# A change to a kernel

A Trainium2 kernel in raw Bass. Each change is traced through the code before it is run; then its result is given, and at the end why.

## The inputs

From the reference program:

~~~python
kernel_name = 'mk_xattn_ffn_d1_seqx_r8_b7a7e5'
~~~

The reference program's inputs, by name, type and shape:

~~~text
x: float32 [4, 256, 256]
ctx_1024: float32 [4, 256, 128]
L0_xattn_in_proj_w: float32 [256, 128]
L0_xattn_conv_w: float32 [256, 1, 4]
L0_xattn_conv_b: float32 [256]
L0_xattn_x_proj_w: float32 [40, 256]
L0_xattn_dt_proj_w: float32 [256, 8]
L0_xattn_dt_proj_b: float32 [256]
L0_xattn_A_log: float32 [256, 16]
L0_xattn_D: float32 [256]
L0_ffn_w1: float32 [1024, 256]
L0_ffn_b1: float32 [1024]
L0_ffn_ln_g: float32 [1024]
L0_ffn_ln_b: float32 [1024]
L0_ffn_w2: float32 [256, 1024]
L0_ffn_b2: float32 [256]
~~~

## The kernel

This version passes the check below. Parts that the changes do not touch are left out, as marked.

~~~python
from contextlib import ExitStack
import concourse.bass as bass
from concourse import mybir
F32 = mybir.dt.float32
BF16 = mybir.dt.bfloat16
I32 = mybir.dt.int32
ACT = mybir.ActivationFunctionType
ALU = mybir.AluOpType
AX = mybir.AxisListType
P = 128
NB, L, D = 4, 256, 256
DM = 128
NS, R, TAPS = 16, 8, 4
HID = 1024
HALVES = D // P
SG = 4
GROUPS = NS // SG
UPB = HALVES * GROUPS
UNITS = NB * UPB
UW = SG * L
RING = 4
TPB = L // P
TILES = NB * TPB
KB = HID // P
HSLOTS = 4
EPS = 1e-5
LEVELS = 127.0
ROUND = 12582912.0
SMALL_E = 2.0 ** -8
C_CONV, C_CB, C_DTB, C_D, C_A = 0, TAPS, TAPS + 1, TAPS + 2, TAPS + 3
CH = C_A + NS
XM = 2 * NS + R
def schedule():
    vec, act, pool, pe = {}, {}, {}, {}
    def put(table, at, *work):
        table.setdefault(at, []).append(work)
    for b in range(1, NB):
        a = UPB * (b - 1)
        put(pe, a, "xdbl", b)
        put(act, a, "copy_xd", b)
        put(pe, a + 1, "dtraw", b)
        put(act, a + 1, "dt_bias", b)
        put(vec, a + 1, "dt_neg", b)
        put(act, a + 2, "dt_exp", b)
        put(pool, a + 2, "dt_series", b)
        put(vec, a + 3, "dt_mask", b)
        put(vec, a + 3, "dt_sum", b)
    for b in (2, 3):
        put(act, b - 1, "copy_xs", b)
        put(vec, b, "conv", b)
    put(act, 4, "silu_u", 2)
    put(act, 4, "silu_u", 3)
    put(act, 5, "weights", 0)
    put(act, 6, "weights", 1)
    put(vec, 6, "weights", 0)
    put(vec, 7, "weights", 1)
    for b in range(NB):
# ... lines 58 to 60 left out
            put(pe, e + 1, "turn_y", 2 * b + h)
            put(vec, e + 2, "x1", 2 * b + h)
        e = UPB * (b + 1)
        put(vec, e + 2, "ln1", b)
        put(pool, e + 2, "root1", b)
        put(vec, e + 3, "quant1", b)
        put(pool, e + 3, "add_b2", b)
        put(pe, e + 3, "turn_q1", b)
        put(act, e + 3, "copy_q1", b)
        for i in range(TPB):
            t = TPB * b + i
            put(pe, e + 4, "mm1", t)
            put(act, e + 5, "silu", t)
            put(vec, e + 6 + i, "bn2", t)
            put(pool, e + 6 + i, "root2a", t)
            put(act, e + 7 + i, "norm", t)
            put(vec, e + 7 + i, "gain", t)
            put(pool, e + 7 + i, "shift", t)
            put(vec, e + 8 + i, "amax2", t)
            put(act, e + 8 + i, "square", t)
            put(pool, e + 9 + i, "root2b", t)
            put(vec, e + 9 + i, "scales2", t)
            put(act, e + 9 + i, "scale2", t)
            put(pool, e + 10 + i, "quant2", t)
            put(pe, e + 10 + i, "turn_q2", t)
            put(act, e + 10 + i, "copy_q2", t)
            put(pe, e + 11 + i, "mm2", t)
            put(vec, e + 12 + i, "res", t)
        for i in range(TPB):
            put(act, e + 5, "gelu", TPB * b + i)
    for works in vec.values():
        works.sort(key=lambda w: w[0] != "gate")
    return vec, act, pool, pe, UNITS + 16
def mixer_ffn(nc, x, ctxT, inwT, xprojT, dtpT, chan, w1T, w2T, rows, ident, spread, out):
    vec_at, act_at, pool_at, pe_at, END = schedule()
    with ExitStack() as ctx:
        def sb(name, shape, dt=F32):
            return ctx.enter_context(nc.sbuf_tensor(name, shape, dt))
        def sem(name):
            return ctx.enter_context(nc.semaphore(name))
        x_nat = sb("x_nat", [P, HALVES, NB, D])
        siluz = sb("siluz", [P, HALVES, NB, L])
        ctx_sb = sb("ctx_sb", [P, NB * L])
# ... lines 104 to 106 left out
        chan_sb = sb("chan_sb", [P, HALVES, CH])
        id_f = sb("id_f", [P, P])
        id_b = sb("id_b", [P, P], BF16)
        ones = sb("ones", [P, P])
        xs = sb("xs", [P, HALVES, L])
        cv = sb("cv", [P, HALVES, NB, L])
        u = cv
        dt = sb("dt", [P, HALVES, NB, L])
# ... lines 115 to 123 left out
        w1q = sb("w1q", [P, HALVES, HID], BF16)
        w2q = sb("w2q", [P, KB, D], BF16)
        rows_sb = sb("rows_sb", [P, 3 * HID + D])
        w_raw = sb("w_raw", [P, 2, 2048])
# ... lines 128 to 135 left out
        res = sb("res", [P, 2, D])
        stats = sb("stats", [P, 8 + 2 + 4, 6])
        zmv = sb("zmv", [P, HALVES * NB, 2])
        zr = sb("zr", [P, 4, HALVES * NB])
# ... lines 140 to 145 left out
        wabs = sb("wabs", [P, 2])
        wmean = sb("wmean", [P, 2, 2])
        m_half = sb("m_half", [P, 8])
        ps = ctx.enter_context(nc.psum_tensor("ps", [P, 8 * 512], F32))
        def bank(n, k=1):
            return ps[:, n * 512:(n + k) * 512]
        yacc = bank(0)[:, 0:L]
        head = bank(1)
        mm2, yT = bank(2)[:, 0:D], bank(2)[:, D:2 * D]
        tq = bank(3).bitcast(BF16)
        mm1 = [bank(4, 2), bank(6, 2)]
        xin = [bank(1), bank(7), bank(4), bank(5)]
        in_ctx, in_inw, in_chan, in_x, in_proj, in_dtp, in_id, in_w1, in_w2, in_rows = (
            sem("in_" + n) for n in ("ctx", "inw", "chan", "x", "proj", "dtp", "id", "w1", "w2", "rows"))
        spread_out = sem("spread_out")
        bc_in = [sem(f"bc_in{g}") for g in range(GROUPS)]
        out_done = [sem("out_done_even"), sem("out_done_odd")]
        consts_set, zeros_set, id_cast = sem("consts_set"), sem("zeros_set"), sem("id_cast")
        z_stats, z_aggr, z_small, z_ready = sem("z_stats"), sem("z_aggr"), sem("z_small"), sem("z_ready")
        expA_done, negA_ready = sem("expA_done"), sem("negA_ready")
        wabs_done, wsum_ready, wmean_step = sem("wabs_done"), sem("wsum_ready"), sem("wmean_step")
        w_scaled, w_clip = sem("w_scaled"), sem("w_clip")
        xin_ready, xs_copied, conv_step, u_ready = sem("xin_ready"), sem("xs_copied"), sem("conv_step"), sem("u_ready")
        xdbl_ready, xd_copied, dtraw_ready = sem("xdbl_ready"), sem("xd_copied"), sem("dtraw_ready")
        dt_v, dt_negd, dt_e, dt_ln = sem("dt_v"), sem("dt_negd"), sem("dt_e"), sem("dt_ln")
        dt_ser, dt_step, dt_cp = sem("dt_ser"), sem("dt_step"), sem("dt_cp")
# ... lines 172 to 184 left out
        def where(k):
            return k // UPB, k // GROUPS % HALVES, k % GROUPS
        block = ctx.enter_context(nc.Block())
        @block.sync
        def _(sp):
            sp.dma_start(ctx_sb[:, :], ctxT).then_inc(in_ctx, 16)
            sp.dma_start(chan_sb[:, :, :], chan).then_inc(in_chan, 16)
            for h in range(HALVES):
                sp.dma_start(x_nat[:, h], x[:, h * P:(h + 1) * P, :].rearrange("b p d -> p b d")).then_inc(in_x, 16)
            sp.dma_start(w_raw[:, 0].rearrange("p (k n) -> p k n", k=HALVES),
                         w1T.rearrange("(k p) n -> p k n", p=P)).then_inc(in_w1, 16)
            sp.dma_start(w_raw[:, 1].rearrange("p (k n) -> p k n", k=KB),
                         w2T.rearrange("(k p) n -> p k n", p=P)).then_inc(in_w2, 16)
            def store(t):
                sp.wait_ge(res_done, t + 1)
                sp.dma_start(out[t // TPB, t % TPB * P:(t % TPB + 1) * P, :], res[:, t % 2, :])\
                    .then_inc(out_done[t % 2], 16)
            for b in range(NB):
                sp.wait_ge(xd_copied, b + 1)
                sp.dma_start(spread[b], xd[0:2 * NS, b, :]).then_inc(spread_out, 16)
                sp.wait_ge(spread_out, 16 * (b + 1))
                for g in range(GROUPS):
                    if b:
                        last = UPB * b - GROUPS + g
                        sp.wait_ge(dbu_done, last + 1)
                        sp.wait_ge(prod_done, last + 1)
                    sp.dma_start(bc[:, g].rearrange("p a s l -> p (a s l)"),
                                 spread[b, 2 * SG * g:2 * SG * (g + 1), :].rearrange("s l -> (s l)").partition_broadcast(P))\
                        .then_inc(bc_in[g], 16)
                if b == 0:
                    sp.dma_start(rows_sb[:, :], rows.partition_broadcast(P)).then_inc(in_rows, 16)
                if b >= 2:
                    for i in range(TPB):
                        store(TPB * (b - 2) + i)
            for t in range(TPB * (NB - 2), TILES):
                store(t)
            for s in out_done:
                sp.wait_ge(s, 16 * TILES // 2)
        @block.tensor
        def _(pe):
            turned, made = [0], [0]
            pe.wait_ge(in_ctx, 16)
            pe.wait_ge(in_inw, 16)
            for b in range(NB):
                for h in range(HALVES):
                    mm = nc.tensor.matmul(xin[b][:, h * L:(h + 1) * L], inw_sb[:, h * P:(h + 1) * P],
                                          ctx_sb[:, b * L:(b + 1) * L], start=True, stop=True)
                mm.then_inc(xin_ready, 1)
            def xdbl(b):
                if b == 0:
                    pe.wait_ge(in_proj, 16)
                    pe.wait_ge(xs_copied, 1)
                else:
                    pe.wait_ge(dt_v, HALVES * b)
                pe.wait_ge(u_ready, b + 1)
                for h in range(HALVES):
                    mm = nc.tensor.matmul(head[0:XM, 0:L], xproj_sb[:, h, :], u[:, h, b, :], start=h == 0, stop=h == 1)
                mm.then_inc(xdbl_ready, 1)
            def dtraw(b):
                if b == 0:
                    pe.wait_ge(in_dtp, 16)
                pe.wait_ge(xd_copied, b + 1)
                for h in range(HALVES):
                    mm = nc.tensor.matmul(head[:, h * L:(h + 1) * L], dtp_sb[2 * NS:XM, h * P:(h + 1) * P],
                                          xd[2 * NS:XM, b, :], start=True, stop=True)
                mm.then_inc(dtraw_ready, 1)
            def sum_states(k):
                b, h, ng = where(k)
                if ng == 0 and k:
                    pe.wait_ge(gate_step, 2 * (k // GROUPS) - 1)
                pe.wait_ge(prod_done, k + 1)
                for i in range(SG):
                    mm = nc.tensor.matmul(yacc, id_f[:, :], st[:, k % RING, i * L:(i + 1) * L],
                                          start=ng == 0 and i == 0, stop=ng == GROUPS - 1 and i == SG - 1)
                mm.then_inc(summed, 1)
            def turn_y(g):
                pe.wait_ge(gate_step, 2 * g + 2)
                if g:
                    pe.wait_ge(x1_half, g)
                if made[0]:
                    pe.wait_ge(res_done, made[0])
                for i in range(TPB):
                    mm = nc.tensor.transpose(yT[:, i * P:(i + 1) * P], yg[:, g % 2, i * P:(i + 1) * P], id_f[:, :])
                mm.then_inc(y_turned, 1)
                turned[0] = g + 1
            def turn_q1(b):
                pe.wait_ge(q1_done, b + 1)
                if b == 0:
# ... lines 273 to 281 left out
            def do_mm1(t):
# ... lines 283 to 285 left out
                if t == 0:
                    pe.wait_ge(in_rows, 16)
                    pe.wait_ge(w_clip, 4)
                    pe.wait_ge(xs_copied, NB)
                if b:
                    pe.wait_ge(silu_done, t - 1)
                for n in range(2):
# ... lines 293 to 296 left out
                mm.then_inc(mm1_done, 1)
            def turn_q2(t):
                pe.wait_ge(q2_done, t + 1)
                pe.wait_ge(q1T_done, made_q1[0])
# ... lines 301 to 313 left out
                mm.then_inc(mm2_done, 1)
                made[0] = t + 1
            made_q1, made_q2 = [0], [0]
            work = {"xdbl": xdbl, "dtraw": dtraw, "turn_y": turn_y, "turn_q1": turn_q1, "mm1": do_mm1,
                    "turn_q2": turn_q2, "mm2": do_mm2}
            xdbl(0)
            dtraw(0)
            pe.wait_ge(in_id, 16)
            pe.wait_ge(wabs_done, 2)
            pe.wait_ge(consts_set, 1)
            nc.tensor.matmul(bank(6)[:, 0:2], ones[:, :], wabs[:, :], start=True, stop=True).then_inc(wsum_ready, 1)
            for k in range(END):
                if 0 <= k - 1 < UNITS:
                    sum_states(k - 1)
# ... lines 328 to 330 left out
        def _(act):
            act.dma_start(inw_sb[:, :], inwT).then_inc(in_inw, 16)
            act.dma_start(xproj_sb[:, :, :], xprojT).then_inc(in_proj, 16)
            act.dma_start(dtp_sb[2 * NS:XM, :], dtpT).then_inc(in_dtp, 16)
            act.dma_start(id_f[:, :], ident).then_inc(in_id, 16)
            def copy_xs(b):
                act.wait_ge(xin_ready, b + 1)
                if b:
                    act.wait_ge(conv_step, 2 * TAPS * b)
                nc.scalar.activation(xs[:, :, :].rearrange("p h l -> p (h l)"), xin[b], ACT.Copy).then_inc(xs_copied, 1)
            def silu_u(b):
                act.wait_ge(conv_step, 2 * TAPS * (b + 1))
                nc.scalar.activation(u[:, :, b, :], cv[:, :, b, :], ACT.Silu).then_inc(u_ready, 1)
            def copy_xd(b):
                act.wait_ge(xdbl_ready, b + 1)
                nc.scalar.activation(xd[:, b, :], head[0:XM, 0:L], ACT.Copy).then_inc(xd_copied, 1)
            def dt_bias(b):
                act.wait_ge(dtraw_ready, b + 1)
                if b:
                    act.wait_ge(dt_step, 3 * b)
                for h in range(HALVES):
                    nc.scalar.activation(sp_v[:, h, :], head[:, h * L:(h + 1) * L], ACT.Identity,
                                         bias=chan_sb[:, h, C_DTB:C_DTB + 1]).then_inc(dt_v, 1)
            def dt_exp(b):
                act.wait_ge(dt_negd, b + 1)
                nc.scalar.activation(sp_e[:, :, :], sp_e[:, :, :], ACT.Exp).then_inc(dt_e, 1)
                act.wait_ge(dt_e, b + 1)
                nc.scalar.activation(sp_ln[:, :, :], sp_e[:, :, :], ACT.Ln, bias=1.0).then_inc(dt_ln, 1)
            def exps(k):
                b, h, ng = where(k)
                if k == 0:
                    act.wait_ge(negA_ready, 1)
                    act.wait_ge(zeros_set, 1)
                act.wait_ge(dt_step, 3 * b + 2)
                if k >= RING:
                    act.wait_ge(scanned, k - RING + 1)
                for i in range(SG):
                    n = SG * ng + i
                    e = nc.scalar.activation(dA[:, k % RING, i * L + 1:(i + 1) * L], dt[:, h, b, 1:L], ACT.Exp,
                                             scale=negA[:, h, n:n + 1])
                e.then_inc(exp_done, 1)
            def scale_weights(i):
                act.wait_ge(wmean_step, 3)
                nc.scalar.activation(w_raw[:, i], w_raw[:, i], ACT.Identity, bias=ROUND,
                                     scale=wmean[:, i, 1:2]).then_inc(w_scaled, 1)
            def copy_q1(b):
                act.wait_ge(q1_turned, b + 1)
                if b:
                    act.wait_ge(mm1_done, TPB * b)
                nc.scalar.activation(q1T[:, :, :, :].rearrange("p t h n -> p (t h n)"), tq[:, 0:TPB * HALVES * P],
                                     ACT.Copy).then_inc(q1T_done, 1)
            def silu(t):
                i = t % TPB
                act.wait_ge(mm1_done, t + 1)
                if t == 0:
                    act.wait_ge(w_clip, 4)
                if t >= HSLOTS:
                    act.wait_ge(q2_done, t - HSLOTS + 1)
                nc.scalar.activation(hid[:, t % HSLOTS], mm1[i], ACT.Silu, scale=sm1[:, 4, i:i + 1]).then_inc(silu_done, 1)
            def gelu(t):
                act.wait_ge(silu_done, t + 1)
                nc.scalar.activation(hid[:, t % HSLOTS], hid[:, t % HSLOTS], ACT.Gelu).then_inc(gelu_done, 1)
            def norm(t):
                act.wait_ge(root2a_step, 3 * t + 3)
                nc.scalar.activation(hid[:, t % HSLOTS], hid[:, t % HSLOTS], ACT.Identity, bias=sm2[:, t % 2, 2:3],
                                     scale=sm2[:, t % 2, 1:2]).then_inc(norm_done, 1)
            def square(t):
                act.wait_ge(shifted, t + 1)
                if t:
                    act.wait_ge(sq_done, t)
                if t >= 2:
                    act.wait_ge(root2b_step, 2 * (t - 2) + 1)
                nc.scalar.activation(junk[:, :], hid[:, t % HSLOTS], ACT.Square,
                                     accum_out=sm2[:, t % 2, 3:4]).then_inc(sq_done, 1)
            def scale2(t):
                act.wait_ge(sc2_step, 6 * t + 3)
                act.wait_ge(amax2_done, t + 1)
                nc.scalar.activation(hid[:, t % HSLOTS], hid[:, t % HSLOTS], ACT.Identity, bias=ROUND,
                                     scale=sm2[:, t % 2, 8:9]).then_inc(w_done, 1)
            def copy_q2(t):
                act.wait_ge(q2_turned, t + 1)
                if t >= 2:
                    act.wait_ge(mm2_done, t - 1)
                nc.scalar.activation(q2T[:, t % 2].rearrange("p k n -> p (k n)"), tq, ACT.Copy).then_inc(q2T_done, 1)
            work = {"copy_xs": copy_xs, "silu_u": silu_u, "copy_xd": copy_xd, "dt_bias": dt_bias, "dt_exp": dt_exp,
                    "weights": scale_weights, "copy_q1": copy_q1, "silu": silu, "gelu": gelu, "norm": norm,
                    "square": square, "scale2": scale2, "copy_q2": copy_q2}
            def silu_z(b):
                act.wait_ge(z_small, 4)
                for h in range(HALVES):
                    j = h * NB + b
                    nc.scalar.activation(siluz[:, h, b, :], x_nat[:, h, b, :], ACT.Silu,
                                         bias=zr[:, 3, j:j + 1], scale=zr[:, 1, j:j + 1]).then_inc(z_ready, 1)
            copy_xs(0)
            silu_u(0)
            copy_xs(1)
            copy_xd(0)
            silu_u(1)
            dt_bias(0)
            silu_z(0)
            silu_z(1)
            silu_z(2)
            silu_z(3)
            nc.scalar.preload_act_table_set("natural_log_exp_and_others")
            act.wait_ge(in_chan, 16)
            nc.scalar.activation(negA[:, :, :], chan_sb[:, :, C_A:CH], ACT.Exp).then_inc(expA_done, 1)
            dt_exp(0)
            exps(0)
            exps(1)
            exps(2)
            for i, s in enumerate((in_w1, in_w2)):
                act.wait_ge(s, 16)
                nc.scalar.activation((w1q if i == 0 else w2q)[:, :, :].rearrange("p k n -> p (k n)"), w_raw[:, i],
                                     ACT.Abs, accum_out=wabs[:, i:i + 1]).then_inc(wabs_done, 1)
            for k in range(END):
                if k + 3 < UNITS:
                    exps(k + 3)
# ... lines 448 to 450 left out
        def _(pool):
            ts, tt = nc.gpsimd.tensor_scalar, nc.gpsimd.tensor_tensor
            nc.gpsimd.memset(ones[:, :], 1.0)
            nc.gpsimd.memset(dA[:, :, :].rearrange("p r (s l) -> p (r s) l", l=L)[:, :, 0:1], 0.0).then_inc(zeros_set, 1)
            nc.gpsimd.memset(m_half[:, :], -0.5).then_inc(consts_set, 1)
            pool.wait_ge(z_aggr, HALVES * NB)
            pool.wait_ge(consts_set, 1)
            ts(zr[:, 0, :], zmv[:, :, 1], EPS, None, ALU.add).then_inc(z_small, 1)
            pool.wait_ge(z_small, 1)
            tt(zr[:, 1, :], zr[:, 0, :], m_half[:, :], ALU.pow).then_inc(z_small, 1)
            pool.wait_ge(z_small, 2)
            tt(zr[:, 2, :], zr[:, 1, :], zmv[:, :, 0], ALU.mult).then_inc(z_small, 1)
            pool.wait_ge(z_small, 3)
            ts(zr[:, 3, :], zr[:, 2, :], -1.0, None, ALU.mult).then_inc(z_small, 1)
            pool.wait_ge(expA_done, 1)
            ts(negA[:, :, :], negA[:, :, :], -1.0, None, ALU.mult).then_inc(negA_ready, 1)
            def dt_series(b):
                pool.wait_ge(dt_e, b + 1)
                if b:
                    pool.wait_ge(dt_step, 3 * b)
                ts(sp_ser[:, :, :], sp_e[:, :, :], -0.5, 1.0, ALU.mult, ALU.add).then_inc(dt_ser, 1)
                pool.wait_ge(dt_ser, 2 * b + 1)
                tt(sp_ser[:, :, :], sp_ser[:, :, :], sp_e[:, :, :], ALU.mult).then_inc(dt_ser, 1)
            def prod(k):
                b, h, ng = where(k)
                pool.wait_ge(bc_in[ng], 16 * (b + 1))
                pool.wait_ge(scanned, k + 1)
                s = st[:, k % RING, :]
                tt(s, s, bc[:, ng, 1].rearrange("p s l -> p (s l)"), ALU.mult).then_inc(prod_done, 1)
            def root1(b):
                pool.wait_ge(mv1_done, TPB * (b + 1))
                if b:
                    pool.wait_ge(sc1_step, 6 * b)
                ts(sm1[:, 0, :], mv1[:, :, 1], 1.0 + EPS, EPS * EPS, ALU.mult, ALU.add).then_inc(root1_step, 1)
                pool.wait_ge(root1_step, 2 * b + 1)
                tt(sm1[:, 1, :], sm1[:, 0, :], m_half[:, 0:TPB], ALU.pow).then_inc(root1_step, 1)
            def add_b2(b):
                pool.wait_ge(xc_done, TPB * (b + 1))
                if b == 0:
                    pool.wait_ge(in_rows, 16)
                tt(x_nat[:, :, b, :], x_nat[:, :, b, :],
                   rows_sb[:, 3 * HID:3 * HID + D].unsqueeze(1).to_broadcast([P, TPB, D]), ALU.add).then_inc(b2_added, 1)
            def root2a(t):
                s = sm2[:, t % 2, :]
                pool.wait_ge(mv2_done, t + 1)
                if t >= 2:
                    pool.wait_ge(norm_done, t - 1)
                ts(s[:, 0:1], mv2[:, t % 2, 1:2], EPS, None, ALU.add).then_inc(root2a_step, 1)
                pool.wait_ge(root2a_step, 3 * t + 1)
                tt(s[:, 1:2], s[:, 0:1], m_half[:, 0:1], ALU.pow).then_inc(root2a_step, 1)
                pool.wait_ge(root2a_step, 3 * t + 2)
                ts(s[:, 2:3], mv2[:, t % 2, 0:1], s[:, 1:2], -1.0, ALU.mult, ALU.mult).then_inc(root2a_step, 1)
            def shift(t):
                h = hid[:, t % HSLOTS]
                pool.wait_ge(gained, t + 1)
                tt(h, h, rows_sb[:, 2 * HID:3 * HID], ALU.add).then_inc(shifted, 1)
            def root2b(t):
                s = sm2[:, t % 2, :]
                pool.wait_ge(sq_done, t + 1)
                if t >= 2:
                    pool.wait_ge(sc2_step, 6 * (t - 1))
                ts(s[:, 4:5], s[:, 3:4], 1.0 / HID, EPS, ALU.mult, ALU.add).then_inc(root2b_step, 1)
                pool.wait_ge(root2b_step, 2 * t + 1)
                tt(s[:, 5:6], s[:, 4:5], m_half[:, 0:1], ALU.pow).then_inc(root2b_step, 1)
            def quant2(t):
                pool.wait_ge(w_done, t + 1)
                if t >= 2:
                    pool.wait_ge(q2_turned, t - 1)
                ts(q2[:, t % 2, :], hid[:, t % HSLOTS], 1.0, -ROUND, ALU.mult, ALU.add).then_inc(q2_done, 1)
            work = {"dt_series": dt_series, "root1": root1, "add_b2": add_b2, "root2a": root2a, "shift": shift,
                    "root2b": root2b, "quant2": quant2}
            dt_series(0)
            for k in range(END):
# ... lines 524 to 528 left out
        def _(dve):
            ts, tt, stt = nc.vector.tensor_scalar, nc.vector.tensor_tensor, nc.vector.scalar_tensor_tensor
            def conv(b):
                n = 2 * TAPS * b
                dve.wait_ge(xs_copied, b + 1)
                for s in range(TAPS):
                    for h in range(HALVES):
                        w = chan_sb[:, h, C_CONV + TAPS - 1 - s:C_CONV + TAPS - s]
                        o = cv[:, h, b, :]
                        if s == 0:
                            ins = ts(o, xs[:, h, :], w, chan_sb[:, h, C_CB:C_CB + 1], ALU.mult, ALU.add)
                        else:
                            dve.wait_ge(conv_step, n + 2 * (s - 1) + h + 1)
                            ins = stt(out=o[:, s:L], in0=xs[:, h, 0:L - s], scalar=w, in1=o[:, s:L],
                                      op0=ALU.mult, op1=ALU.add)
                        ins.then_inc(conv_step, 1)
            def dt_neg(b):
                dve.wait_ge(dt_v, HALVES * (b + 1))
                if b:
                    dve.wait_ge(dt_step, 3 * b)
                stt(out=sp_e[:, :, :], in0=sp_v[:, :, :], scalar=-1.0, in1=sp_v[:, :, :], op0=ALU.mult,
                    op1=ALU.min).then_inc(dt_negd, 1)
            def dt_mask(b):
                dve.wait_ge(dt_e, b + 1)
                ts(sp_mask[:, :, :], sp_e[:, :, :], SMALL_E, None, ALU.is_lt).then_inc(dt_step, 1)
            def dt_sum(b):
                dve.wait_ge(dt_step, 3 * b + 1)
                dve.wait_ge(dt_ln, b + 1)
                dve.wait_ge(dt_ser, 2 * b + 2)
                flat = "p h l -> p (h l)"
                nc.vector.copy_predicated(sp_ln[:, :, :].rearrange(flat), sp_mask[:, :, :].rearrange(flat).bitcast(I32),
                                          sp_ser[:, :, :].rearrange(flat)).then_inc(dt_cp, 1)
                dve.wait_ge(dt_cp, b + 1)
                stt(out=dt[:, :, b, :], in0=sp_v[:, :, :], scalar=0.0, in1=sp_ln[:, :, :], op0=ALU.max,
                    op1=ALU.add).then_inc(dt_step, 1)
                dve.wait_ge(dt_step, 3 * b + 2)
                tt(dtu[:, :, b, :], dt[:, :, b, :], u[:, :, b, :], ALU.mult).then_inc(dt_step, 1)
            def mult(k):
                b, h, ng = where(k)
                dve.wait_ge(bc_in[ng], 16 * (b + 1))
                if ng == 0 and h == 0:
                    dve.wait_ge(dt_step, 3 * b + 3)
                if k >= RING:
                    dve.wait_ge(scanned, k - RING + 1)
                tt(dBu[:, k % RING, :].rearrange("p (s l) -> p s l", s=SG),
                   dtu[:, h, b, :].unsqueeze(1).to_broadcast([P, SG, L]), bc[:, ng, 0], ALU.mult).then_inc(dbu_done, 1)
            def scan(k):
                dve.wait_ge(dbu_done, k + 1)
                dve.wait_ge(exp_done, k + 1)
                if k >= RING:
                    dve.wait_ge(summed, k - RING + 1)
                nc.vector.tensor_tensor_scan(st[:, k % RING, :], dA[:, k % RING, :], dBu[:, k % RING, :], 0.0,
                                             ALU.mult, ALU.add).then_inc(scanned, 1)
            def clip_weights(i):
                n = 2 * i
                q = (w1q if i == 0 else w2q)[:, :, :].rearrange("p k n -> p (k n)")
                dve.wait_ge(w_scaled, i + 1)
                ts(w_raw[:, i], w_raw[:, i], ROUND, -1.0, ALU.subtract, ALU.max).then_inc(w_clip, 1)
                dve.wait_ge(w_clip, n + 1)
                ts(q, w_raw[:, i], 1.0, None, ALU.min).then_inc(w_clip, 1)
# ... lines 589 to 599 left out
            def add_x1(g):
                b, h = g // 2, g % 2
                dve.wait_ge(y_turned, g + 1)
                tt(x_nat[:, :, b, h * P:(h + 1) * P], x_nat[:, :, b, h * P:(h + 1) * P],
                   yT.rearrange("p (t d) -> p t d", t=TPB), ALU.add).then_inc(x1_half, 1)
# ... lines 605 to 655 left out
            def gain(t):
                h = hid[:, t % HSLOTS]
                dve.wait_ge(norm_done, t + 1)
                tt(h, h, rows_sb[:, HID:2 * HID], ALU.mult).then_inc(gained, 1)
            def do_amax2(t):
                dve.wait_ge(shifted, t + 1)
                if t >= 2:
                    dve.wait_ge(sc2_step, 6 * (t - 1))
                nc.vector.tensor_reduce(am2[:, t % 2:t % 2 + 1], hid[:, t % HSLOTS], AX.X, ALU.max,
                                        apply_absolute_value=True).then_inc(amax2_done, 1)
            def scales2(t):
                n, s = 6 * t, [sm2[:, t % 2, j:j + 1] for j in range(12)]
                dve.wait_ge(amax2_done, t + 1)
                if t >= 2:
                    dve.wait_ge(w_done, t - 1)
                    dve.wait_ge(res_done, t - 1)
                ts(s[6], am2[:, t % 2:t % 2 + 1], 1.0 / LEVELS, None, ALU.mult).then_inc(sc2_step, 1)
                dve.wait_ge(sc2_step, n + 1)
                nc.vector.reciprocal(s[7], s[6]).then_inc(sc2_step, 1)
                dve.wait_ge(sc2_step, n + 2)
                dve.wait_ge(root2b_step, 2 * t + 2)
                stt(out=s[8], in0=s[5], scalar=LEVELS / EPS, in1=s[7], op0=ALU.mult, op1=ALU.min).then_inc(sc2_step, 1)
                tt(s[9], s[6], s[5], ALU.mult).then_inc(sc2_step, 1)
                dve.wait_ge(sc2_step, n + 4)
                ts(s[10], s[9], EPS / LEVELS, wmean[:, 1, 0:1], ALU.max, ALU.mult).then_inc(sc2_step, 1)
                dve.wait_ge(sc2_step, n + 5)
                dve.sem_inc(sc2_step, 1)
            def result(t):
# ... lines 684 to 687 left out
                    dve.wait_ge(out_done[t % 2], 16 * (t // 2))
                stt(out=res[:, t % 2, :], in0=mm2, scalar=sm2[:, t % 2, 10:11], in1=x_nat[:, i, b, :],
                    op0=ALU.mult, op1=ALU.add).then_inc(res_done, 1)
            dve.wait_ge(in_chan, 16)
            conv(0)
            conv(1)
            dve.wait_ge(in_x, 16 * HALVES)
            for j in range(HALVES * NB):
                nc.vector.bn_stats(stats[:, j, :], x_nat[:, j // NB, j % NB, :]).then_inc(z_stats, 1)
            for j in range(HALVES * NB):
                dve.wait_ge(z_stats, j + 1)
                nc.vector.bn_aggr(zmv[:, j, :], stats[:, j, :]).then_inc(z_aggr, 1)
            dt_neg(0)
            dve.wait_ge(in_id, 16)
            nc.vector.tensor_copy(id_b[:, :], id_f[:, :]).then_inc(id_cast, 1)
            dt_mask(0)
            dt_sum(0)
            mult(0)
            work = {"conv": conv, "dt_neg": dt_neg, "dt_mask": dt_mask, "dt_sum": dt_sum, "weights": clip_weights,
                    "gate": gate, "x1": add_x1, "ln1": ln1, "quant1": quant1, "bn2": bn2, "gain": gain,
                    "amax2": do_amax2, "scales2": scales2, "res": result}
            for k in range(END):
                if k + 1 < UNITS:
                    mult(k + 1)
                if k < UNITS:
                    scan(k)
                if k == 1:
                    dve.wait_ge(wsum_ready, 1)
                    for i in range(2):
                        ts(wmean[:, i, 0:1], bank(6)[:, i:i + 1], 1.0 / (HID * D), EPS, ALU.mult, ALU.max)\
                            .then_inc(wmean_step, 1)
                    dve.wait_ge(wmean_step, 2)
                    nc.vector.reciprocal(wmean[:, :, 1], wmean[:, :, 0]).then_inc(wmean_step, 1)
                for name, i in vec_at.get(k, []):
                    work[name](i)
def kernel(x, ctx_1024, L0_xattn_in_proj_w, L0_xattn_conv_w, L0_xattn_conv_b, L0_xattn_x_proj_w,
           L0_xattn_dt_proj_w, L0_xattn_dt_proj_b, L0_xattn_A_log, L0_xattn_D, L0_ffn_w1, L0_ffn_b1,
           L0_ffn_ln_g, L0_ffn_ln_b, L0_ffn_w2, L0_ffn_b2):
    import numpy as np
    import concourse.bacc as bacc
    from concourse.bass_utils import run_bass_kernel_spmd
    def halves(a):
        return np.ascontiguousarray(a.reshape(HALVES, P, -1).transpose(1, 0, 2))
    f = np.asarray
    xp = f(L0_xattn_x_proj_w)
    bcw = xp[R:].reshape(2, GROUPS, SG, D).transpose(1, 0, 2, 3).reshape(2 * NS, D)
    chan = np.concatenate([f(L0_xattn_conv_w)[:, 0, :], f(L0_xattn_conv_b)[:, None], f(L0_xattn_dt_proj_b)[:, None],
                           f(L0_xattn_D)[:, None], f(L0_xattn_A_log)], axis=1)
    data = {
        "x": np.ascontiguousarray(f(x)),
        "ctxT": np.ascontiguousarray(f(ctx_1024).reshape(NB * L, DM).T),
        "inwT": np.ascontiguousarray(f(L0_xattn_in_proj_w).T),
        "xprojT": halves(np.concatenate([bcw, xp[:R]], axis=0).T),
        "dtpT": np.ascontiguousarray(f(L0_xattn_dt_proj_w).T),
        "chan": halves(chan),
        "w1T": np.ascontiguousarray(f(L0_ffn_w1).T),
        "w2T": np.ascontiguousarray(f(L0_ffn_w2).T),
        "rows": np.concatenate([f(L0_ffn_b1), f(L0_ffn_ln_g), f(L0_ffn_ln_b), f(L0_ffn_b2)]),
        "ident": np.eye(P, dtype=np.float32),
    }
    nc = bacc.Bacc("TRN2", target_bir_lowering=False, num_devices=1)
    args = [nc.dram_tensor(n, a.shape, mybir.dt.from_np(a.dtype), kind="ExternalInput").ap() for n, a in data.items()]
    spread = nc.dram_tensor("spread", (NB, 2 * NS, L), F32, kind="Internal").ap()
    out = nc.dram_tensor("out", (NB, L, D), F32, kind="ExternalOutput").ap()
    mixer_ffn(nc, *args, spread, out)
    r = run_bass_kernel_spmd(nc, [data], core_ids=[0])
    return r.results[0]["out"]
~~~

## The check

Each version is built for the chip and then run in the instruction-level simulator with its race detector on. The run must end, and the outputs must be finite and agree with the reference within bounds. A version can fail by a data race, a semaphore race, a deadlock, NaN or inf, wrong values, a read of memory that it has not written, or a refusal by the build. The simulator fills memory that was never written with NaN and refuses most reads of bytes that still belong to an earlier tile. The race detector takes semaphore waits and drains, with what follows from them, as order. Queue order serves between TensorE's matmuls and transposes, except in the row-tile case below; on another engine it does not order a compute instruction's write after an earlier compute instruction's read, whatever the distance. It also counts as data races, when nothing orders them, two engines on one PSUM bank and 32-partition quadrant, reads included; two matmuls from different row tiles of one tiling mode into one bank and quadrant; and two Pool instructions in which different Q7 cores both read or both write the same 16 partitions, the cores being counted from each operand's start partition. A wait on an engine's compute instruction covers its earlier compute instructions. Most reads of SBUF or PSUM bytes last written under another tensor's name are refused, padding included.

## Change 1, to the kernel above

~~~diff
--- before.py
+++ after.py
@@ -30,26 +30,39 @@
 C_CONV, C_CB, C_DTB, C_D, C_A = 0, TAPS, TAPS + 1, TAPS + 2, TAPS + 3
 CH = C_A + NS
 XM = 2 * NS + R
+LAG = {"ln1": 2, "root1": 2, "quant1": 3, "turn_q1": 3, "add_b2": 4, "copy_q1": 4, "mm1": 5, "silu": 6, "gelu": 6,
+       "bn2": 8, "root2a": 8, "norm": 9, "gain": 10, "shift": 10, "amax2": 11, "square": 11, "root2b": 11,
+       "scales2": 12, "scale2": 13, "quant2": 13, "turn_q2": 13, "copy_q2": 14, "mm2": 14, "res": 15}
+DTLAG = {"xdbl": 0, "copy_xd": 1, "dtraw": 1, "dt_bias": 2, "dt_neg": 3, "dt_exp": 3, "dt_series": 3, "dt_mask": 4,
+         "dt_sum": 4}
+SPLIT = {"gain", "shift", "amax2", "square", "root2b", "scales2", "scale2", "quant2", "turn_q2", "copy_q2", "mm2", "res"}
+VECTOR = ("dt_neg", "dt_mask", "dt_sum", "ln1", "quant1", "bn2", "gain", "amax2", "scales2", "res")
+SCALAR = ("copy_xd", "dt_bias", "dt_exp", "copy_q1", "silu", "gelu", "norm", "square", "scale2", "copy_q2")
+POOL = ("dt_series", "root1", "add_b2", "root2a", "shift", "root2b", "quant2")
+PER_TILE = ("mm1", "silu", "gelu", "bn2", "root2a", "norm", "gain", "shift", "amax2", "square", "root2b", "scales2",
+            "scale2", "quant2", "turn_q2", "copy_q2", "mm2", "res")
 def schedule():
     vec, act, pool, pe = {}, {}, {}, {}
     def put(table, at, *work):
         table.setdefault(at, []).append(work)
+    def place(step, at, i):
+        table = vec if step in VECTOR else act if step in SCALAR else pool if step in POOL else pe
+        put(table, at, step, i)
     for b in range(1, NB):
-        a = UPB * (b - 1)
-        put(pe, a, "xdbl", b)
-        put(act, a, "copy_xd", b)
-        put(pe, a + 1, "dtraw", b)
-        put(act, a + 1, "dt_bias", b)
-        put(vec, a + 1, "dt_neg", b)
-        put(act, a + 2, "dt_exp", b)
-        put(pool, a + 2, "dt_series", b)
-        put(vec, a + 3, "dt_mask", b)
-        put(vec, a + 3, "dt_sum", b)
-    for b in (2, 3):
-        put(act, b - 1, "copy_xs", b)
-        put(vec, b, "conv", b)
+        for step, lag in DTLAG.items():
+            place(step, UPB * (b - 1) + lag, b)
+    put(vec, 0, "z_norm", 0)
+    put(pool, 0, "z_root", 0)
+    put(vec, 1, "conv", 2)
+    put(vec, 2, "conv", 3)
+    put(act, 1, "sum_weights", 0)
+    put(act, 1, "sum_weights", 1)
+    put(pe, 2, "wsum", 0)
+    put(vec, 3, "wmean", 0)
     put(act, 4, "silu_u", 2)
     put(act, 4, "silu_u", 3)
+    for b in range(NB):
+        put(act, 4, "silu_z", b)
     put(act, 5, "weights", 0)
     put(act, 6, "weights", 1)
     put(vec, 6, "weights", 0)
@@ -61,36 +74,17 @@
             put(pe, e + 1, "turn_y", 2 * b + h)
             put(vec, e + 2, "x1", 2 * b + h)
         e = UPB * (b + 1)
-        put(vec, e + 2, "ln1", b)
-        put(pool, e + 2, "root1", b)
-        put(vec, e + 3, "quant1", b)
-        put(pool, e + 3, "add_b2", b)
-        put(pe, e + 3, "turn_q1", b)
-        put(act, e + 3, "copy_q1", b)
-        for i in range(TPB):
-            t = TPB * b + i
-            put(pe, e + 4, "mm1", t)
-            put(act, e + 5, "silu", t)
-            put(vec, e + 6 + i, "bn2", t)
-            put(pool, e + 6 + i, "root2a", t)
-            put(act, e + 7 + i, "norm", t)
-            put(vec, e + 7 + i, "gain", t)
-            put(pool, e + 7 + i, "shift", t)
-            put(vec, e + 8 + i, "amax2", t)
-            put(act, e + 8 + i, "square", t)
-            put(pool, e + 9 + i, "root2b", t)
-            put(vec, e + 9 + i, "scales2", t)
-            put(act, e + 9 + i, "scale2", t)
-            put(pool, e + 10 + i, "quant2", t)
-            put(pe, e + 10 + i, "turn_q2", t)
-            put(act, e + 10 + i, "copy_q2", t)
-            put(pe, e + 11 + i, "mm2", t)
-            put(vec, e + 12 + i, "res", t)
-        for i in range(TPB):
-            put(act, e + 5, "gelu", TPB * b + i)
-    for works in vec.values():
-        works.sort(key=lambda w: w[0] != "gate")
-    return vec, act, pool, pe, UNITS + 16
+        for step, lag in LAG.items():
+            if step in PER_TILE:
+                for i in range(TPB):
+                    place(step, e + lag + i * (step in SPLIT), TPB * b + i)
+            else:
+                place(step, e + lag, b)
+    order = {"gate": -3, "turn_y": -2, "x1": -1}
+    for table in (vec, pe):
+        for works in table.values():
+            works.sort(key=lambda w: order.get(w[0], 0))
+    return vec, act, pool, pe, UNITS + max(LAG.values()) + 2
 def mixer_ffn(nc, x, ctxT, inwT, xprojT, dtpT, chan, w1T, w2T, rows, ident, spread, out):
     vec_at, act_at, pool_at, pe_at, END = schedule()
     with ExitStack() as ctx:
@@ -108,7 +102,6 @@
         id_f = sb("id_f", [P, P])
         id_b = sb("id_b", [P, P], BF16)
         ones = sb("ones", [P, P])
-        xs = sb("xs", [P, HALVES, L])
         cv = sb("cv", [P, HALVES, NB, L])
         u = cv
         dt = sb("dt", [P, HALVES, NB, L])
@@ -155,8 +148,8 @@
         tq = bank(3).bitcast(BF16)
         mm1 = [bank(4, 2), bank(6, 2)]
         xin = [bank(1), bank(7), bank(4), bank(5)]
-        in_ctx, in_inw, in_chan, in_x, in_proj, in_dtp, in_id, in_w1, in_w2, in_rows = (
-            sem("in_" + n) for n in ("ctx", "inw", "chan", "x", "proj", "dtp", "id", "w1", "w2", "rows"))
+        in_ctx0, in_ctx, in_inw, in_chan, in_x, in_proj, in_dtp, in_id, in_w1, in_w2, in_rows = (
+            sem("in_" + n) for n in ("ctx0", "ctx", "inw", "chan", "x", "proj", "dtp", "id", "w1", "w2", "rows"))
         spread_out = sem("spread_out")
         bc_in = [sem(f"bc_in{g}") for g in range(GROUPS)]
         out_done = [sem("out_done_even"), sem("out_done_odd")]
@@ -165,7 +158,7 @@
         expA_done, negA_ready = sem("expA_done"), sem("negA_ready")
         wabs_done, wsum_ready, wmean_step = sem("wabs_done"), sem("wsum_ready"), sem("wmean_step")
         w_scaled, w_clip = sem("w_scaled"), sem("w_clip")
-        xin_ready, xs_copied, conv_step, u_ready = sem("xin_ready"), sem("xs_copied"), sem("conv_step"), sem("u_ready")
+        xin_ready, conv_step, u_ready = sem("xin_ready"), sem("conv_step"), sem("u_ready")
         xdbl_ready, xd_copied, dtraw_ready = sem("xdbl_ready"), sem("xd_copied"), sem("dtraw_ready")
         dt_v, dt_negd, dt_e, dt_ln = sem("dt_v"), sem("dt_negd"), sem("dt_e"), sem("dt_ln")
         dt_ser, dt_step, dt_cp = sem("dt_ser"), sem("dt_step"), sem("dt_cp")
@@ -187,8 +180,9 @@
         block = ctx.enter_context(nc.Block())
         @block.sync
         def _(sp):
-            sp.dma_start(ctx_sb[:, :], ctxT).then_inc(in_ctx, 16)
+            sp.dma_start(ctx_sb[:, 0:L], ctxT[:, 0:L]).then_inc(in_ctx0, 16)
             sp.dma_start(chan_sb[:, :, :], chan).then_inc(in_chan, 16)
+            sp.dma_start(ctx_sb[:, L:NB * L], ctxT[:, L:NB * L]).then_inc(in_ctx, 16)
             for h in range(HALVES):
                 sp.dma_start(x_nat[:, h], x[:, h * P:(h + 1) * P, :].rearrange("b p d -> p b d")).then_inc(in_x, 16)
             sp.dma_start(w_raw[:, 0].rearrange("p (k n) -> p k n", k=HALVES),
@@ -213,27 +207,25 @@
                         .then_inc(bc_in[g], 16)
                 if b == 0:
                     sp.dma_start(rows_sb[:, :], rows.partition_broadcast(P)).then_inc(in_rows, 16)
-                if b >= 2:
-                    for i in range(TPB):
-                        store(TPB * (b - 2) + i)
-            for t in range(TPB * (NB - 2), TILES):
+            for t in range(TILES):
                 store(t)
             for s in out_done:
                 sp.wait_ge(s, 16 * TILES // 2)
         @block.tensor
         def _(pe):
             turned, made = [0], [0]
-            pe.wait_ge(in_ctx, 16)
             pe.wait_ge(in_inw, 16)
-            for b in range(NB):
+            def xproject(b):
+                pe.wait_ge(*((in_ctx, 16) if b else (in_ctx0, 16)))
                 for h in range(HALVES):
                     mm = nc.tensor.matmul(xin[b][:, h * L:(h + 1) * L], inw_sb[:, h * P:(h + 1) * P],
                                           ctx_sb[:, b * L:(b + 1) * L], start=True, stop=True)
                 mm.then_inc(xin_ready, 1)
+            xproject(0)
+            xproject(1)
             def xdbl(b):
                 if b == 0:
                     pe.wait_ge(in_proj, 16)
-                    pe.wait_ge(xs_copied, 1)
                 else:
                     pe.wait_ge(dt_v, HALVES * b)
                 pe.wait_ge(u_ready, b + 1)
@@ -257,6 +249,10 @@
                     mm = nc.tensor.matmul(yacc, id_f[:, :], st[:, k % RING, i * L:(i + 1) * L],
                                           start=ng == 0 and i == 0, stop=ng == GROUPS - 1 and i == SG - 1)
                 mm.then_inc(summed, 1)
+            def wsum(_):
+                pe.wait_ge(wabs_done, 2)
+                pe.wait_ge(consts_set, 1)
+                nc.tensor.matmul(bank(6)[:, 0:2], ones[:, :], wabs[:, :], start=True, stop=True).then_inc(wsum_ready, 1)
             def turn_y(g):
                 pe.wait_ge(gate_step, 2 * g + 2)
                 if g:
@@ -286,7 +282,7 @@
                 if t == 0:
                     pe.wait_ge(in_rows, 16)
                     pe.wait_ge(w_clip, 4)
-                    pe.wait_ge(xs_copied, NB)
+                    pe.wait_ge(conv_step, 2 * TAPS * NB)
                 if b:
                     pe.wait_ge(silu_done, t - 1)
                 for n in range(2):
@@ -314,14 +310,13 @@
                 mm.then_inc(mm2_done, 1)
                 made[0] = t + 1
             made_q1, made_q2 = [0], [0]
-            work = {"xdbl": xdbl, "dtraw": dtraw, "turn_y": turn_y, "turn_q1": turn_q1, "mm1": do_mm1,
+            work = {"wsum": wsum, "xdbl": xdbl, "dtraw": dtraw, "turn_y": turn_y, "turn_q1": turn_q1, "mm1": do_mm1,
                     "turn_q2": turn_q2, "mm2": do_mm2}
             xdbl(0)
             dtraw(0)
+            xproject(2)
+            xproject(3)
             pe.wait_ge(in_id, 16)
-            pe.wait_ge(wabs_done, 2)
-            pe.wait_ge(consts_set, 1)
-            nc.tensor.matmul(bank(6)[:, 0:2], ones[:, :], wabs[:, :], start=True, stop=True).then_inc(wsum_ready, 1)
             for k in range(END):
                 if 0 <= k - 1 < UNITS:
                     sum_states(k - 1)
@@ -333,11 +328,6 @@
             act.dma_start(xproj_sb[:, :, :], xprojT).then_inc(in_proj, 16)
             act.dma_start(dtp_sb[2 * NS:XM, :], dtpT).then_inc(in_dtp, 16)
             act.dma_start(id_f[:, :], ident).then_inc(in_id, 16)
-            def copy_xs(b):
-                act.wait_ge(xin_ready, b + 1)
-                if b:
-                    act.wait_ge(conv_step, 2 * TAPS * b)
-                nc.scalar.activation(xs[:, :, :].rearrange("p h l -> p (h l)"), xin[b], ACT.Copy).then_inc(xs_copied, 1)
             def silu_u(b):
                 act.wait_ge(conv_step, 2 * TAPS * (b + 1))
                 nc.scalar.activation(u[:, :, b, :], cv[:, :, b, :], ACT.Silu).then_inc(u_ready, 1)
@@ -412,36 +402,30 @@
                 if t >= 2:
                     act.wait_ge(mm2_done, t - 1)
                 nc.scalar.activation(q2T[:, t % 2].rearrange("p k n -> p (k n)"), tq, ACT.Copy).then_inc(q2T_done, 1)
-            work = {"copy_xs": copy_xs, "silu_u": silu_u, "copy_xd": copy_xd, "dt_bias": dt_bias, "dt_exp": dt_exp,
-                    "weights": scale_weights, "copy_q1": copy_q1, "silu": silu, "gelu": gelu, "norm": norm,
-                    "square": square, "scale2": scale2, "copy_q2": copy_q2}
+            def sum_weights(i):
+                act.wait_ge((in_w1, in_w2)[i], 16)
+                nc.scalar.activation((w1q, w2q)[i][:, :, :].rearrange("p k n -> p (k n)"), w_raw[:, i],
+                                     ACT.Abs, accum_out=wabs[:, i:i + 1]).then_inc(wabs_done, 1)
             def silu_z(b):
                 act.wait_ge(z_small, 4)
                 for h in range(HALVES):
                     j = h * NB + b
                     nc.scalar.activation(siluz[:, h, b, :], x_nat[:, h, b, :], ACT.Silu,
                                          bias=zr[:, 3, j:j + 1], scale=zr[:, 1, j:j + 1]).then_inc(z_ready, 1)
-            copy_xs(0)
+            work = {"silu_u": silu_u, "silu_z": silu_z, "sum_weights": sum_weights, "copy_xd": copy_xd, "dt_bias": dt_bias, "dt_exp": dt_exp,
+                    "weights": scale_weights, "copy_q1": copy_q1, "silu": silu, "gelu": gelu, "norm": norm,
+                    "square": square, "scale2": scale2, "copy_q2": copy_q2}
             silu_u(0)
-            copy_xs(1)
             copy_xd(0)
             silu_u(1)
-            dt_bias(0)
-            silu_z(0)
-            silu_z(1)
-            silu_z(2)
-            silu_z(3)
             nc.scalar.preload_act_table_set("natural_log_exp_and_others")
             act.wait_ge(in_chan, 16)
             nc.scalar.activation(negA[:, :, :], chan_sb[:, :, C_A:CH], ACT.Exp).then_inc(expA_done, 1)
+            dt_bias(0)
             dt_exp(0)
             exps(0)
             exps(1)
             exps(2)
-            for i, s in enumerate((in_w1, in_w2)):
-                act.wait_ge(s, 16)
-                nc.scalar.activation((w1q if i == 0 else w2q)[:, :, :].rearrange("p k n -> p (k n)"), w_raw[:, i],
-                                     ACT.Abs, accum_out=wabs[:, i:i + 1]).then_inc(wabs_done, 1)
             for k in range(END):
                 if k + 3 < UNITS:
                     exps(k + 3)
@@ -453,17 +437,18 @@
             nc.gpsimd.memset(ones[:, :], 1.0)
             nc.gpsimd.memset(dA[:, :, :].rearrange("p r (s l) -> p (r s) l", l=L)[:, :, 0:1], 0.0).then_inc(zeros_set, 1)
             nc.gpsimd.memset(m_half[:, :], -0.5).then_inc(consts_set, 1)
-            pool.wait_ge(z_aggr, HALVES * NB)
-            pool.wait_ge(consts_set, 1)
-            ts(zr[:, 0, :], zmv[:, :, 1], EPS, None, ALU.add).then_inc(z_small, 1)
-            pool.wait_ge(z_small, 1)
-            tt(zr[:, 1, :], zr[:, 0, :], m_half[:, :], ALU.pow).then_inc(z_small, 1)
-            pool.wait_ge(z_small, 2)
-            tt(zr[:, 2, :], zr[:, 1, :], zmv[:, :, 0], ALU.mult).then_inc(z_small, 1)
-            pool.wait_ge(z_small, 3)
-            ts(zr[:, 3, :], zr[:, 2, :], -1.0, None, ALU.mult).then_inc(z_small, 1)
             pool.wait_ge(expA_done, 1)
             ts(negA[:, :, :], negA[:, :, :], -1.0, None, ALU.mult).then_inc(negA_ready, 1)
+            def z_root(_):
+                pool.wait_ge(z_aggr, HALVES * NB)
+                pool.wait_ge(consts_set, 1)
+                ts(zr[:, 0, :], zmv[:, :, 1], EPS, None, ALU.add).then_inc(z_small, 1)
+                pool.wait_ge(z_small, 1)
+                tt(zr[:, 1, :], zr[:, 0, :], m_half[:, :], ALU.pow).then_inc(z_small, 1)
+                pool.wait_ge(z_small, 2)
+                tt(zr[:, 2, :], zr[:, 1, :], zmv[:, :, 0], ALU.mult).then_inc(z_small, 1)
+                pool.wait_ge(z_small, 3)
+                ts(zr[:, 3, :], zr[:, 2, :], -1.0, None, ALU.mult).then_inc(z_small, 1)
             def dt_series(b):
                 pool.wait_ge(dt_e, b + 1)
                 if b:
@@ -517,7 +502,7 @@
                 if t >= 2:
                     pool.wait_ge(q2_turned, t - 1)
                 ts(q2[:, t % 2, :], hid[:, t % HSLOTS], 1.0, -ROUND, ALU.mult, ALU.add).then_inc(q2_done, 1)
-            work = {"dt_series": dt_series, "root1": root1, "add_b2": add_b2, "root2a": root2a, "shift": shift,
+            work = {"z_root": z_root, "dt_series": dt_series, "root1": root1, "add_b2": add_b2, "root2a": root2a, "shift": shift,
                     "root2b": root2b, "quant2": quant2}
             dt_series(0)
             for k in range(END):
@@ -530,16 +515,16 @@
             ts, tt, stt = nc.vector.tensor_scalar, nc.vector.tensor_tensor, nc.vector.scalar_tensor_tensor
             def conv(b):
                 n = 2 * TAPS * b
-                dve.wait_ge(xs_copied, b + 1)
+                dve.wait_ge(xin_ready, b + 1)
                 for s in range(TAPS):
                     for h in range(HALVES):
                         w = chan_sb[:, h, C_CONV + TAPS - 1 - s:C_CONV + TAPS - s]
                         o = cv[:, h, b, :]
                         if s == 0:
-                            ins = ts(o, xs[:, h, :], w, chan_sb[:, h, C_CB:C_CB + 1], ALU.mult, ALU.add)
+                            ins = ts(o, xin[b][:, h * L:(h + 1) * L], w, chan_sb[:, h, C_CB:C_CB + 1], ALU.mult, ALU.add)
                         else:
                             dve.wait_ge(conv_step, n + 2 * (s - 1) + h + 1)
-                            ins = stt(out=o[:, s:L], in0=xs[:, h, 0:L - s], scalar=w, in1=o[:, s:L],
+                            ins = stt(out=o[:, s:L], in0=xin[b][:, h * L:(h + 1) * L - s], scalar=w, in1=o[:, s:L],
                                       op0=ALU.mult, op1=ALU.add)
                         ins.then_inc(conv_step, 1)
             def dt_neg(b):
@@ -688,22 +673,30 @@
                     dve.wait_ge(out_done[t % 2], 16 * (t // 2))
                 stt(out=res[:, t % 2, :], in0=mm2, scalar=sm2[:, t % 2, 10:11], in1=x_nat[:, i, b, :],
                     op0=ALU.mult, op1=ALU.add).then_inc(res_done, 1)
+            def z_norm(_):
+                dve.wait_ge(in_x, 16 * HALVES)
+                for j in range(HALVES * NB):
+                    nc.vector.bn_stats(stats[:, j, :], x_nat[:, j // NB, j % NB, :]).then_inc(z_stats, 1)
+                for j in range(HALVES * NB):
+                    dve.wait_ge(z_stats, j + 1)
+                    nc.vector.bn_aggr(zmv[:, j, :], stats[:, j, :]).then_inc(z_aggr, 1)
+            def mean_weights(_):
+                dve.wait_ge(wsum_ready, 1)
+                for i in range(2):
+                    ts(wmean[:, i, 0:1], bank(6)[:, i:i + 1], 1.0 / (HID * D), EPS, ALU.mult, ALU.max)\
+                        .then_inc(wmean_step, 1)
+                dve.wait_ge(wmean_step, 2)
+                nc.vector.reciprocal(wmean[:, :, 1], wmean[:, :, 0]).then_inc(wmean_step, 1)
             dve.wait_ge(in_chan, 16)
             conv(0)
             conv(1)
-            dve.wait_ge(in_x, 16 * HALVES)
-            for j in range(HALVES * NB):
-                nc.vector.bn_stats(stats[:, j, :], x_nat[:, j // NB, j % NB, :]).then_inc(z_stats, 1)
-            for j in range(HALVES * NB):
-                dve.wait_ge(z_stats, j + 1)
-                nc.vector.bn_aggr(zmv[:, j, :], stats[:, j, :]).then_inc(z_aggr, 1)
             dt_neg(0)
             dve.wait_ge(in_id, 16)
             nc.vector.tensor_copy(id_b[:, :], id_f[:, :]).then_inc(id_cast, 1)
             dt_mask(0)
             dt_sum(0)
             mult(0)
-            work = {"conv": conv, "dt_neg": dt_neg, "dt_mask": dt_mask, "dt_sum": dt_sum, "weights": clip_weights,
+            work = {"z_norm": z_norm, "wmean": mean_weights, "conv": conv, "dt_neg": dt_neg, "dt_mask": dt_mask, "dt_sum": dt_sum, "weights": clip_weights,
                     "gate": gate, "x1": add_x1, "ln1": ln1, "quant1": quant1, "bn2": bn2, "gain": gain,
                     "amax2": do_amax2, "scales2": scales2, "res": result}
             for k in range(END):
@@ -711,13 +704,6 @@
                     mult(k + 1)
                 if k < UNITS:
                     scan(k)
-                if k == 1:
-                    dve.wait_ge(wsum_ready, 1)
-                    for i in range(2):
-                        ts(wmean[:, i, 0:1], bank(6)[:, i:i + 1], 1.0 / (HID * D), EPS, ALU.mult, ALU.max)\
-                            .then_inc(wmean_step, 1)
-                    dve.wait_ge(wmean_step, 2)
-                    nc.vector.reciprocal(wmean[:, :, 1], wmean[:, :, 0]).then_inc(wmean_step, 1)
                 for name, i in vec_at.get(k, []):
                     work[name](i)
 def kernel(x, ctx_1024, L0_xattn_in_proj_w, L0_xattn_conv_w, L0_xattn_conv_b, L0_xattn_x_proj_w,
~~~

### Trace

1. The diff in order.
   - `LAG`, `DTLAG` and `place` replace the hand-written slots. `END` becomes 32+15+2 = 49. Vector and tensor lists are sorted gate, turn_y, x1, rest.
   - `xs` and `xs_copied` go. `in_ctx0` arrives and the ctx load is split in two.
   - Stores move after all broadcasts.
   - `xproject(2)` and `xproject(3)` follow `dtraw(0)`. `wsum` moves to slot 2. mm1 waits `conv_step`.
   - ScalarE: `copy_xs` goes, `sum_weights` is in slot 1, `silu_z` in slot 4, and `dt_bias(0)` comes after the negA Exp.
   - Pool: `z_root` is in slot 0, after negA.
   - VectorE: conv reads `xin[b]` in PSUM, `z_norm` is in slot 0, wmean in slot 3, and conv(2), conv(3) in slots 1 and 2.

2. Placement. The last res is t=7: e=32, slot 32+15+1 = 48, and `range(49)` reaches it. Every LAG and DTLAG name outside the three tuples (xdbl, dtraw, turn_q1, mm1, turn_q2, mm2) is tensor work. `wsum`, `wmean`, `z_norm`, `z_root` and `sum_weights` each have a `work` entry on their engine.

3. Conv operands. `in0=xin[b][:, h * L:(h + 1) * L - s]` is fp32 PSUM, the scalar and `in1` are SBUF, and the output is SBUF. The Trainium skill (PSUM) allows one tensor input from PSUM on VectorE, so this is legal. For h=1, s=3 the columns are 256..508, which are 253 elements, matching `o[:, 3:256]`. The removed copy was a plain fp32 Copy, so values are unchanged.

4. Does any writer reach an xin bank too soon?
   - Bank 1: `xdbl(0)` waits `u_ready` 1. `silu_u(0)` gives it after `conv_step` 8, when conv(0)'s eight reads are finished.
   - Banks 4, 5 and 7: mm1(0) waits `conv_step` 2*4*4 = 32, and mm1(1) follows it in the tensor queue.
   - Bank 6: `wsum` writes it and wmean reads it. mm1(0) waits `w_clip` 4, which follows `w_scaled`, which follows `wmean_step` 3.
   - `xproject(2)` and `xproject(3)` write banks 4 and 5, which nothing uses before then.
   - Two `start=True` matmuls in one bank use disjoint columns. The second clears bits only, so the first half's data stays.

5. Context halves. `xproject(0)` reads columns 0:256 after `in_ctx0`. `xproject(1)` reads 256:512 after `in_ctx`. Each semaphore has one DMA and one total of 16, so no count can be filled by the other.

6. Start-up cycle hunt.
   - Tensor does xproject 0 and 1, then xdbl(0), which needs silu_u(0), which needs conv(0), which needs `xin_ready` 1.
   - ScalarE does copy_xd(0), silu_u(1), negA and dt_bias(0) (needing dtraw(0)), then dt_exp(0) needs dt_neg(0), which VectorE reaches after conv(1).
   - Pool waits only `expA_done` before dt_series(0); ScalarE reaches that without Pool.
   - dt_mask(0) and dt_sum(0) then proceed, and mult(0) gets its broadcast. Nothing here needs z.
   - In slot 0 `z_root` needs `z_norm`, which needs mult(1), scan(0) and the x load. Scan(0) needs exps(0), before ScalarE's loop. No cycle appears.

7. Weights.
   - ScalarE slot 1 gives `wabs_done` 2, tensor slot 2 the matmul, vector slot 3 `wmean_step` 3, ScalarE slots 5 and 6 scale and vector slots 6 and 7 clip.
   - `scale_weights` overwrites `w_raw`, read by `sum_weights` on the same engine. The chain `wabs_done`, `wsum_ready`, `wmean_step` orders the write after that read.

8. Dt chain for b=1: xdbl 0, copy_xd 1, dtraw 1, dt_bias 2, dt_neg, dt_exp and dt_series 3, dt_mask and dt_sum 4. `exps(8)` is in ScalarE slot 5 and needs `dt_step` 5, given in vector slot 4. Scan(4) needs exps(4) from ScalarE slot 1. For b=2, xdbl in slot 8 needs `u_ready` 3, given in slot 4. The chain advances.

9. Feed-forward, block 0, e=8, meeting block 1, e=16.
   - ln1(0) shares slot 10 with x1(1), and the sort puts x1 first.
   - turn_q1(1) is in slot 19 and copy_q1(1) in 20, before turn_q2(0) in 21, which waits `q1T_done` for `made_q1[0]`.
   - Tensor slot 22 has turn_q2(1), then mm2(0). ScalarE slot 22 has scale2(1), copy_q2(0), silu(2), silu(3), gelu(2), gelu(3). If turn_q2(1) waits for copy_q2(0), that copy waits only for turn_q2(0), already issued.
   - silu(2) needs mm1(2) from tensor slot 21. res(0) in 23 needs mm2(0), and res(1) in 24 needs mm2(1) from 23.
   - turn_y in slot 25 waits `res_done` 2, already due. `scales2(2)` in slot 28 needs `res_done` 1.
   - silu(4), in slot 30, needs `q2_done` 1 from slot 21.

10. Stores after broadcasts: can res block? res(2) in slot 31 waits for store(0). SP's last broadcasts need `dbu_done` and `prod_done` up to 24, from about slot 23, and mult(31) in slot 30 has already needed them. SP is then free, and res(0) was made in slot 23. The last t=7 waits for store(5), issued in order.

11. The moved `silu_z` reads `x_nat[:, h, b, :]` on ScalarE in slot 4, while `add_x1(0)` writes `x_nat[:, :, 0, 0:P]` in vector slot 6. Are the reads ordered first? Formerly every `exps` followed the silu_z calls, so `exp_done` closed it. Now scan(6) needs exps(6) of ScalarE slot 3, before silu_z, so that edge is gone. The remaining path is silu_z → `z_ready` → gate → `gate_step` 2 → turn_y → `y_turned` 1 → add_x1. It covers both halves only if gate(0) waits for at least 2 of `z_ready`. The gate body is left out, so its count is not printed and this stays open. add_x1(1) in slot 10 follows exps issued after slot 4, so it is ordered.

12. The other side of z: `z_norm` reads `x_nat` on VectorE, and the `z_stats` 8 wait orders those reads before any add_x1. `z_ready` reaches 8 from ScalarE slot 4, which needs only scan(3), conv(3) and `z_small` 4. No gate count up to 8 can deadlock, in vector slot 4 or 5.

13. Left out: bn2, gate, ln1, quant1, result, turn_q1 and parts of schedule, do_mm1, turn_q2 and do_mm2. Their waits cannot be read.

14. Weighing. The printed lines show no cycle, no illegal operand and no value change. The new PSUM reads by conv are the widest new access, closed for bank 1 by `pe.wait_ge(u_ready, b + 1)` and for the others by `pe.wait_ge(conv_step, 2 * TAPS * NB)`. The riskiest order is silu_z's read against add_x1(0), which rests on gate's `z_ready` wait. Should it fail, a data race would come first. The forecast is a pass, with that reservation.

Verdict before the run: it passes the check (chance of passing: 71 in 100).

### Result

The version passed the check.

## Why change 1 passed

A near version deadlocked:

~~~text
DeadlockException: Deadlock detected!
simulate(): machine quiescent with 42 timeline(s) still parked — deadlock:
  core 0 I-1203: parked on SemWait { wait: SyncWait { sync_type: semaphore, id: 147, ant_name: Some("scanned"), wait_mode: sem_ge_imm, wait_value: Some(24), wait_reg: None }, receive_overhead_ns: 35 }
  core 0 I-1807: parked on SemWait { wait: SyncWait { sync_type: semaphore, id: 112, ant_name: Some("bc_in0"), wait_mode: sem_ge_imm, wait_value: Some(64), wait_reg: None }, receive_overhead_ns: 11 }
[cut]
~~~

From that version to this one:

~~~diff
--- before.py
+++ after.py
@@ -208,8 +208,5 @@
                 if b == 0:
                     sp.dma_start(rows_sb[:, :], rows.partition_broadcast(P)).then_inc(in_rows, 16)
-                if b >= 2:
-                    for i in range(TPB):
-                        store(TPB * (b - 2) + i)
-            for t in range(TPB * (NB - 2), TILES):
+            for t in range(TILES):
                 store(t)
             for s in out_done:
~~~

The easiest place to break was SP's queue, which both stores results and feeds broadcasts. The near version called `store(TPB * (b - 2) + i)` inside the batch loop. At b=2 SP therefore stopped at `sp.wait_ge(res_done, t + 1)` for t=0, before issuing any b=3 broadcast.

With the new lag, res(0) sits in vector slot 8+15 = 23. There `mult(k + 1)`, which is mult(24), runs first and waits `bc_in[0]` for 16*(3+1) = 64. Broadcast, mult(24), res(0) and store(0) form a cycle.

The message fits. The park on `bc_in0` 64 is likely mult(24). The park on `scanned` 24 is likely prod(23) or exps(27), starved because scan(23) follows mult(24). The message names neither.

`for t in range(TILES):` after the batch loop keeps it right. The b=3, g=0 broadcast now needs `xd_copied` 4, the `spread_out` wait, and `dbu_done` and `prod_done` 21, all due before slot 23. The first res that needs a store, res(2), is in slot 31, after mult(31) has consumed the last broadcast.

In the original kernel the in-loop stores were safe: res(0) and res(1) sat in slots 20 and 21, ahead of mult(24). The deciding rule, in-order waits on each queue, comes from the code and the message.

On a chip. No chip run of this version is shown, and a pass in the simulator leaves that open.

The trace in hindsight. The forecast was right. Step 10 decided it: it checked that the late stores cannot block res and that broadcasts come first. It did not say what the old in-loop stores would do at res lag 15.

Step 12 is false in "needs only scan(3), conv(3) and z_small 4". ScalarE reaches slot 4 only after dt_exp(1), which waits `dt_negd` 2 from vector slot 3, and after `sum_weights`, which waits `in_w1` and `in_w2`. No cycle follows.

Step 11 rested on the left-out gate body. The passing run found no race there, so that doubt is settled for the simulator. Step 9 also leaned on left-out waits in turn_q2, do_mm2 and result.

To carry over. When a change delays a result step in a hand-scheduled kernel, check whether the queue that stores it must also issue a later load. Compare the slot of the result with the slot where the same producer engine first waits for that load.
